# A change to a kernel

A Trainium2 kernel in raw Bass. Each change is traced through the code before it is run; then its result is given, and at the end why.

## The inputs

The reference program's inputs, by name, type and shape:

~~~text
dense_ctx: float32 [512, 16]
ids: int32 [512, 32]
tbl_0: float32 [125000, 64]
tbl_1: float32 [1000, 64]
tbl_2: float32 [12500, 64]
tbl_3: float32 [1000, 64]
tbl_4: float32 [1250, 64]
tbl_5: float32 [12500, 64]
tbl_6: float32 [12500, 64]
tbl_7: float32 [1000, 64]
tbl_8: float32 [12500, 64]
tbl_9: float32 [125000, 64]
tbl_10: float32 [1250, 64]
tbl_11: float32 [1250, 64]
tbl_12: float32 [12500, 64]
tbl_13: float32 [1250, 64]
tbl_14: float32 [1000, 64]
tbl_15: float32 [1000, 64]
tbl_16: float32 [1250, 64]
tbl_17: float32 [125000, 64]
tbl_18: float32 [12500, 64]
tbl_19: float32 [1000, 64]
tbl_20: float32 [1000, 64]
tbl_21: float32 [1250, 64]
tbl_22: float32 [1250, 64]
tbl_23: float32 [12500, 64]
tbl_24: float32 [12500, 64]
tbl_25: float32 [1250, 64]
tbl_26: float32 [1000, 64]
tbl_27: float32 [1000, 64]
tbl_28: float32 [1000, 64]
tbl_29: float32 [1000, 64]
tbl_30: float32 [1250, 64]
tbl_31: float32 [1000, 64]
W_top1: float32 [512, 512]
b_top1: float32 [512]
W_top2: float32 [512, 256]
b_top2: float32 [256]
W_top3: float32 [256, 1]
L0_rec_w: float32 [496, 64, 64]
~~~

## The kernel

This version passes the check below.

~~~python
from contextlib import ExitStack
import numpy as np
import concourse.bass as bass
from concourse import mybir
F32 = mybir.dt.float32
F32R = mybir.dt.float32r
I32 = mybir.dt.int32
U32 = mybir.dt.uint32
ALU = mybir.AluOpType
ACT = mybir.ActivationFunctionType
P = 128
FIELDS = 32
EMB = 64
BATCH = 512
BCH = BATCH // P
DENSE = 16
H1, H2 = 512, 256
N1, N2 = H1 // P, H2 // P
BLOCKS = []
for _x in range(1, FIELDS):
    _ms = list(range((_x + 1) // 2))
    if len(BLOCKS) % 2:
        _last = BLOCKS[-1][1]
        _ms.remove(_last)
        _ms.insert(0, _last)
    BLOCKS += [(_x, _m) for _m in _ms]
NB = len(BLOCKS)
QUADS = NB // 4
ZCH = QUADS // 16
CH = 16
WCH = NB // CH
WCOLS = CH * P
QUADS_PER_W = CH // 4
assert NB == 256 and ZCH * P == FIELDS * (FIELDS - 1) // 2 + DENSE
FIRST = {x: min(n for n, b in enumerate(BLOCKS) if b[0] == x) // 4 for x in range(1, FIELDS)}
LAST = {x: max(n for n, b in enumerate(BLOCKS) if b[0] == x) // 4 for x in range(1, FIELDS)}
def half(n):
    x, m = BLOCKS[n]
    return 2 * m + 1 == x
def z_row(n, r):
    q, c = divmod(n, 4)
    return (q // 16) * P + 32 * c + 2 * (q % 16) + r
ER = 12
XR = 4
RAWR = 3
WSR = 6
AHEAD = 2
L_AHEAD = 2
L_DVE = 10
PREP = {0: -1}
for _x in range(1, FIELDS):
    PREP[_x] = max(-1, FIRST[_x] - AHEAD, LAST.get(_x - XR, -1), PREP[_x - 1])
    assert PREP[_x] < FIRST[_x]
PREPS = {q: [x for x in range(FIELDS) if PREP[x] == q] for q in range(-1, QUADS)}
def dlrm_tower(nc, tables, ids, w, dense, w1, b1, w2, b2, w3, ident, out):
    with ExitStack() as ctx:
        def sb(name, shape, dt=F32):
            return ctx.enter_context(nc.sbuf_tensor(name, shape, dt))
        def ps(name, shape):
            return ctx.enter_context(nc.psum_tensor(name, shape, F32))
        def sem(name):
            return ctx.enter_context(nc.semaphore(name))
        idx = sb("idx", [P, BCH, FIELDS], I32)
        identity = sb("identity", [P, P])
        emb = sb("emb", [P, ER, BCH, 2, EMB])
        eT = sb("eT", [P, FIELDS // 2, BATCH])
        xh = sb("xh", [P, XR, BATCH], F32R)
        xl = sb("xl", [P, XR, BATCH], F32R)
        raw = sb("raw", [P, RAWR, WCOLS])
        ws = sb("ws", [P, WSR, WCOLS], F32R)
        prod = sb("prod", [P, 2, 4, BATCH])
        select = sb("select", [P, 64])
        zT = sb("zT", [P, ZCH, BATCH])
        denseT = sb("denseT", [P, ZCH, BATCH])
        w1s = sb("w1s", [P, ZCH, H1])
        w2s = sb("w2s", [P, N1, H2])
        w3s = sb("w3s", [P, N2])
        b1s = sb("b1s", [P, N1])
        b2s = sb("b2s", [P, N2])
        h1 = prod[:, QUADS % 2, :, :]
        h2 = sb("h2", [P, N2, BATCH])
        y = sb("y", [1, BATCH])
        pu = ps("pu", [P, 4, BATCH])
        pt = ps("pt", [P, 2, BATCH])
        pz = ps("pz", [P, 2, BATCH])
        s_idx = sem("idx_in")
        s_ident = sem("identity_in")
        s_emb = [sem(f"emb_in{x}") for x in range(FIELDS)]
        s_raw = [sem(f"raw_in{i}") for i in range(RAWR)]
        s_mlp = sem("mlp_in")
        zeroed = sem("select_zeroed")
        selected = sem("select_ready")
        wh_ready = sem("w_high_ready")
        wl_dve = sem("w_low_by_vector")
        wl_pool = sem("w_low_by_gpsimd")
        e_twice = sem("e_twice")
        xt_ready = sem("transposed")
        xh_ready = sem("x_high_ready")
        et_ready = sem("eT_ready")
        xl_ready = sem("x_low_ready")
        u_ready = sem("u_ready")
        mult_done = sem("mult_done")
        sum_done = sem("sum_done")
        z_out = sem("z_in_sbuf")
        h1_ready = sem("h1_ready")
        h1_act = sem("h1_by_scalar")
        h1_dve = sem("h1_by_vector")
        h2_ready = sem("h2_ready")
        h2_act = sem("h2_by_scalar")
        h2_dve = sem("h2_by_vector")
        y_ready = sem("y_ready")
        y_out = sem("y_in_sbuf")
        stored = sem("stored")
        block = ctx.enter_context(nc.Block())
        def wl_wait(eng, k):
            if k < L_DVE:
                eng.wait_ge(wl_dve, k + 1)
            else:
                eng.wait_ge(wl_pool, k + 1 - L_DVE)
        @block.sync
        def _(sp):
            sp.dma_start(idx[:], ids).then_inc(s_idx, 16)
            sp.dma_start(identity[:], ident).then_inc(s_ident, 16)
            for k in range(WCH):
                if k >= RAWR:
                    sp.wait_ge(wh_ready, k - RAWR + 1)
                    wl_wait(sp, k - RAWR)
                for h in range(2):
                    sp.dma_start(raw[EMB * h:EMB * (h + 1), k % RAWR, :],
                                 w[:, k * WCOLS:(k + 1) * WCOLS]).then_inc(s_raw[k % RAWR], 16)
                if k == 5:
                    sp.dma_start(denseT[:], dense).then_inc(s_mlp, 16)
                    sp.dma_start(w1s[:], w1).then_inc(s_mlp, 16)
                    sp.dma_start(w2s[:], w2).then_inc(s_mlp, 16)
                    sp.dma_start(w3s[:], w3).then_inc(s_mlp, 16)
                    sp.dma_start(b1s[:], b1).then_inc(s_mlp, 16)
                    sp.dma_start(b2s[:], b2).then_inc(s_mlp, 16)
            sp.wait_ge(y_out, 1)
            sp.dma_start(out, y[:]).then_inc(stored, 16)
            sp.wait_ge(stored, 16)
        def low_part(eng, k, a, b):
            high = ws[EMB:P, k % WSR, a:b]
            return eng.tensor_tensor(high, raw[EMB:P, k % RAWR, a:b], high.bitcast(F32), ALU.subtract)
        @block.gpsimd
        def _(pool):
            pool.wait_ge(s_idx, 16)
            for x in range(FIELDS):
                if x >= ER:
                    pool.wait_ge(xt_ready, x - ER + 1)
                for c in range(BCH):
                    nc.gpsimd.indirect_dma_start(
                        out=emb[:, x % ER, c, 0, :], out_offset=None, in_=tables[x],
                        in_offset=bass.IndirectOffsetOnAxis(ap=idx[:, c, x:x + 1].bitcast(U32), axis=0),
                    ).then_inc(s_emb[x], 16)
            for x in range(FIELDS):
                pool.wait_ge(s_emb[x], 16 * BCH)
            for k in range(L_DVE, WCH):
                pool.wait_ge(wh_ready, k + 1)
                low_part(nc.gpsimd, k, 0, WCOLS).then_inc(wl_pool, 1)
        @block.scalar
        def _(act):
            def split_w(k):
                act.wait_ge(s_raw[k % RAWR], 32 * (k // RAWR + 1))
                if k >= WSR:
                    act.wait_ge(u_ready, 2 * QUADS_PER_W * (k - WSR + 1))
                nc.scalar.copy(ws[:, k % WSR, :], raw[:, k % RAWR, :]).then_inc(wh_ready, 1)
            def twice(x):
                act.wait_ge(s_emb[x], 16 * BCH)
                nc.scalar.copy(emb[:, x % ER, :, 1, :], emb[:, x % ER, :, 0, :]).then_inc(e_twice, 1)
            def prepare(x):
                act.wait_ge(xt_ready, x + 1)
                if x > 0:
                    if x > XR:
                        act.wait_ge(u_ready, 2 * (LAST[x - XR] + 1))
                    nc.scalar.copy(xh[:, x % XR, :], pt[:, x % 2, :]).then_inc(xh_ready, 1)
                h = slice(EMB * (x % 2), EMB * (x % 2) + EMB)
                nc.scalar.copy(eT[h, x // 2, :], pt[h, x % 2, :]).then_inc(et_ready, 1)
            done = 0
            for q in range(-1, QUADS):
                while done < WCH and QUADS_PER_W * (done - L_AHEAD - 1) <= q:
                    split_w(done)
                    done += 1
                for x in PREPS[q]:
                    if x == 0:
                        twice(0)
                    if x + 1 < FIELDS:
                        twice(x + 1)
                    prepare(x)
            act.wait_ge(s_mlp, 6 * 16)
            for n in range(0, N1, 2):
                act.wait_ge(h1_ready, n + 1)
                nc.scalar.activation(h1[:, n, :], pu[:, n, :], ACT.Relu, bias=b1s[:, n:n + 1]).then_inc(h1_act, 1)
            for n in range(0, N2, 2):
                act.wait_ge(h2_ready, n + 1)
                nc.scalar.activation(h2[:, n, :], pt[:, n, :], ACT.Relu, bias=b2s[:, n:n + 1]).then_inc(h2_act, 1)
            act.wait_ge(y_ready, 1)
            nc.scalar.copy(y[:], pz[0:1, 0, :]).then_inc(y_out, 1)
        @block.vector
        def _(dve):
            nc.vector.memset(select[:], 0.0).then_inc(zeroed, 1)
            dve.wait_ge(zeroed, 1)
            nc.vector.memset(select[0:EMB, 30:31], 1.0).then_inc(selected, 1)
            nc.vector.memset(select[EMB:P, 31:32], 1.0).then_inc(selected, 1)
            def split_w(k, part, parts):
                dve.wait_ge(wh_ready, k + 1)
                n = WCOLS // parts
                i = low_part(nc.vector, k, part * n, (part + 1) * n)
                if part == parts - 1:
                    i.then_inc(wl_dve, 1)
            def prepare(x):
                dve.wait_ge(xh_ready, x)
                dve.wait_ge(et_ready, x + 1)
                nc.vector.tensor_tensor(xl[:, x % XR, :], pt[:, x % 2, :], xh[:, x % XR, :].bitcast(F32),
                                        ALU.subtract).then_inc(xl_ready, 1)
            def multiply(n):
                q, a = n // 4, n % 4
                (xa, ma), (xb, mb) = BLOCKS[n], BLOCKS[n + 1]
                dve.wait_ge(u_ready, n // 2 + 1)
                dve.wait_ge(et_ready, xb + 1)
                if q >= 2:
                    dve.wait_ge(sum_done, q - 1)
                if ma == mb:
                    e = eT[:, ma:ma + 1, :].broadcast_to([P, 2, BATCH])
                else:
                    assert mb == ma + 1 or xa == xb
                    e = eT[:, ma:mb + 1:mb - ma, :]
                nc.vector.tensor_tensor(prod[:, q % 2, a:a + 2, :], pu[:, a:a + 2, :], e,
                                        ALU.mult).then_inc(mult_done, 1)
            def z_rows(c):
                if c == 0:
                    dve.wait_ge(s_mlp, 6 * 16)
                dve.wait_ge(sum_done, 16 * (c + 1))
                nc.vector.tensor_tensor(zT[:, c, :], pz[:, c % 2, :], denseT[:, c, :],
                                        ALU.add).then_inc(z_out, 1)
            for k in range(L_AHEAD):
                split_w(k, 0, 1)
            for x in PREPS[-1]:
                if x > 0:
                    prepare(x)
            for q in range(QUADS):
                multiply(4 * q)
                multiply(4 * q + 2)
                for x in PREPS[q]:
                    prepare(x)
                k = q // QUADS_PER_W + L_AHEAD
                if k < L_DVE:
                    split_w(k, q % QUADS_PER_W, QUADS_PER_W)
                if q >= 17 and (q - 17) % 16 == 0:
                    z_rows((q - 17) // 16)
            z_rows(ZCH - 1)
            for n in range(1, N1, 2):
                dve.wait_ge(h1_ready, n + 1)
                nc.vector.tensor_scalar(h1[:, n, :], pu[:, n, :], b1s[:, n:n + 1], 0.0, ALU.add,
                                        ALU.max).then_inc(h1_dve, 1)
            for n in range(1, N2, 2):
                dve.wait_ge(h2_ready, n + 1)
                nc.vector.tensor_scalar(h2[:, n, :], pt[:, n, :], b2s[:, n:n + 1], 0.0, ALU.add,
                                        ALU.max).then_inc(h2_dve, 1)
        @block.tensor
        def _(pe):
            def transpose(x):
                pe.wait_ge(e_twice, x + 1)
                if x >= 2:
                    pe.wait_ge(et_ready, x - 1)
                if x >= 3:
                    pe.wait_ge(xl_ready, x - 2)
                for c in range(BCH):
                    i = nc.tensor.transpose(pt[:, x % 2, c * P:(c + 1) * P],
                                            emb[:, x % ER, c, :, :].rearrange("p t i -> p (t i)"), identity[:])
                i.then_inc(xt_ready, 1)
            def products(q):
                if q % QUADS_PER_W == 0:
                    pe.wait_ge(wh_ready, q // QUADS_PER_W + 1)
                    wl_wait(pe, q // QUADS_PER_W)
                for n in range(4 * q, 4 * q + 4):
                    x, _ = BLOCKS[n]
                    if n % 2 == 0 and q >= 1:
                        pe.wait_ge(mult_done, n // 2 - 1)
                    if n == 0 or BLOCKS[n - 1][0] != x:
                        pe.wait_ge(xh_ready, x)
                        pe.wait_ge(xl_ready, x)
                    k, at = n // CH, n % CH * P
                    weights = ws[:, k % WSR, at:at + P]
                    nc.tensor.matmul(pu[:, n % 4, :], weights, xh[:, x % XR, :], start=True, stop=False)
                    i = nc.tensor.matmul(pu[:, n % 4, :], weights, xl[:, x % XR, :], start=False, stop=True)
                    if n % 2:
                        i.then_inc(u_ready, 1)
            def sums(q):
                c, s = divmod(q, 16)
                pe.wait_ge(mult_done, 2 * q + 2)
                if s == 0 and c >= 2:
                    pe.wait_ge(z_out, c - 1)
                for a in range(4):
                    k = EMB if half(4 * q + a) else P
                    i = nc.tensor.matmul(pz[32 * a:32 * a + 32, c % 2, :], select[0:k, 30 - 2 * s:62 - 2 * s],
                                         prod[0:k, q % 2, a, :], start=(s == 0), stop=(s == 15))
                i.then_inc(sum_done, 1)
            pe.wait_ge(s_ident, 16)
            pe.wait_ge(selected, 2)
            for x in PREPS[-1]:
                transpose(x)
            for q in range(QUADS):
                products(q)
                for x in PREPS[q]:
                    transpose(x)
                if q >= 1:
                    sums(q - 1)
            sums(QUADS - 1)
            pe.wait_ge(s_mlp, 6 * 16)
            pe.wait_ge(z_out, ZCH)
            for n in range(N1):
                for c in range(ZCH):
                    i = nc.tensor.matmul(pu[:, n, :], w1s[:, c, n * P:(n + 1) * P], zT[:, c, :],
                                         start=(c == 0), stop=(c == ZCH - 1))
                i.then_inc(h1_ready, 1)
            for n in range(N2):
                for c in range(N1):
                    if n == 0:
                        pe.wait_ge(h1_dve if c % 2 else h1_act, c // 2 + 1)
                    i = nc.tensor.matmul(pt[:, n, :], w2s[:, c, n * P:(n + 1) * P], h1[:, c, :],
                                         start=(c == 0), stop=(c == N1 - 1))
                i.then_inc(h2_ready, 1)
            for c in range(N2):
                pe.wait_ge(h2_dve if c % 2 else h2_act, c // 2 + 1)
                i = nc.tensor.matmul(pz[0:1, 0, :], w3s[:, c:c + 1], h2[:, c, :],
                                     start=(c == 0), stop=(c == N2 - 1))
            i.then_inc(y_ready, 1)
def kernel(**inputs):
    import concourse.bacc as bacc
    from concourse.bass_utils import run_bass_kernel_spmd
    w = np.asarray(inputs["L0_rec_w"])
    pair = {}
    for i in range(FIELDS - 1):
        for j in range(i + 1, FIELDS):
            pair[i, j] = len(pair)
    order = [pair[2 * m + (0 if half(n) else r), x] for n, (x, m) in enumerate(BLOCKS) for r in range(2)]
    w_blocks = np.ascontiguousarray(w[order].transpose(2, 0, 1).reshape(EMB, NB * P))
    rows = np.zeros(ZCH * P, np.int64)
    dense_rows = []
    for n, (x, m) in enumerate(BLOCKS):
        rows[z_row(n, 0)] = pair[2 * m, x]
        if half(n):
            rows[z_row(n, 1)] = len(pair) + len(dense_rows)
            dense_rows.append(z_row(n, 1))
        else:
            rows[z_row(n, 1)] = pair[2 * m + 1, x]
    w1 = np.asarray(inputs["W_top1"])[rows].reshape(ZCH, P, H1).transpose(1, 0, 2)
    dense = np.zeros((ZCH * P, BATCH), np.float32)
    dense[dense_rows] = np.asarray(inputs["dense_ctx"]).T
    dense = dense.reshape(ZCH, P, BATCH).transpose(1, 0, 2)
    arrays = {
        "ids": np.asarray(inputs["ids"]).reshape(BCH, P, FIELDS).transpose(1, 0, 2),
        "w": w_blocks,
        "dense": dense,
        "w1": w1,
        "b1": np.asarray(inputs["b_top1"]).reshape(N1, P).T,
        "w2": np.asarray(inputs["W_top2"]).reshape(N1, P, H2).transpose(1, 0, 2),
        "b2": np.asarray(inputs["b_top2"]).reshape(N2, P).T,
        "w3": np.asarray(inputs["W_top3"]).reshape(N2, P).T,
        "ident": np.eye(P, dtype=np.float32),
    }
    for f in range(FIELDS):
        arrays[f"tbl_{f}"] = np.asarray(inputs[f"tbl_{f}"])
    arrays = {f"in_{k}": np.ascontiguousarray(v) for k, v in arrays.items()}
    nc = bacc.Bacc("TRN2", target_bir_lowering=False, num_devices=1)
    aps = {k[3:]: nc.dram_tensor(k, v.shape, mybir.dt.from_np(v.dtype), kind="ExternalInput").ap()
           for k, v in arrays.items()}
    out = nc.dram_tensor("out_y", (BATCH, 1), F32, kind="ExternalOutput").ap()
    dlrm_tower(nc, [aps[f"tbl_{f}"] for f in range(FIELDS)], aps["ids"], aps["w"], aps["dense"],
               aps["w1"], aps["b1"], aps["w2"], aps["b2"], aps["w3"], aps["ident"],
               out.rearrange("b o -> o b"))
    r = run_bass_kernel_spmd(nc, [arrays], core_ids=[0])
    return r.results[0]["out_y"]
~~~

## The check

Each version is built for the chip and then run in the instruction-level simulator with its race detector on. The run must end, and the outputs must be finite and agree with the reference within bounds. A version can fail by a data race, a semaphore race, a deadlock, NaN or inf, wrong values, a read of memory that it has not written, or a refusal by the build. The simulator fills memory that was never written with NaN and refuses most reads of bytes that still belong to an earlier tile.

## Change 1, to the kernel above

~~~diff
--- before.py
+++ after.py
@@ -30,28 +30,52 @@
 CH = 16
 WCH = NB // CH
 WCOLS = CH * P
-QUADS_PER_W = CH // 4
+STEPS_PER_W = CH // 4
 assert NB == 256 and ZCH * P == FIELDS * (FIELDS - 1) // 2 + DENSE
-FIRST = {x: min(n for n, b in enumerate(BLOCKS) if b[0] == x) // 4 for x in range(1, FIELDS)}
-LAST = {x: max(n for n, b in enumerate(BLOCKS) if b[0] == x) // 4 for x in range(1, FIELDS)}
+HALVED = 16
+HB = BATCH // 2
+PARTS = [(x, b, HB) for b in (0, HB) for x in range(HALVED)] + [(x, 0, BATCH) for x in range(HALVED, FIELDS)]
+NP = len(PARTS)
+NH = sum(x < HALVED for x, _ in BLOCKS)
+STEPS = [(n, b, HB) for b in (0, HB) for n in range(0, NH, 4)] + [(n, 0, BATCH) for n in range(NH, NB, 4)]
+assert NH == 64
+def part_of(n, b):
+    x = BLOCKS[n][0]
+    return next(j for j, p in enumerate(PARTS) if p[:2] == (x, b))
+FIRST, LAST = {}, {}
+for _t, (_n, _b, _) in enumerate(STEPS):
+    for _i in range(4):
+        FIRST.setdefault(part_of(_n + _i, _b), _t)
+        LAST[part_of(_n + _i, _b)] = _t
+def splits(j):
+    return sum(x > 0 for x, _, _ in PARTS[:j + 1])
 def half(n):
     x, m = BLOCKS[n]
     return 2 * m + 1 == x
 def z_row(n, r):
     q, c = divmod(n, 4)
     return (q // 16) * P + 32 * c + 2 * (q % 16) + r
-ER = 12
+ER = 10
 XR = 4
 RAWR = 3
 WSR = 6
 AHEAD = 2
-L_AHEAD = 2
-L_DVE = 10
+L_AHEAD = 3
+PIECES_PER_STEP = 1
+H_AHEAD = 2
+L_DVE = 9
+L_POOL_FROM = 38
 PREP = {0: -1}
-for _x in range(1, FIELDS):
-    PREP[_x] = max(-1, FIRST[_x] - AHEAD, LAST.get(_x - XR, -1), PREP[_x - 1])
-    assert PREP[_x] < FIRST[_x]
-PREPS = {q: [x for x in range(FIELDS) if PREP[x] == q] for q in range(-1, QUADS)}
+for _j in range(1, NP):
+    PREP[_j] = max(-1, FIRST.get(_j, FIRST.get(_j + 1)) - AHEAD, LAST.get(_j - XR, -1), PREP[_j - 1])
+    assert PREP[_j] < FIRST.get(_j, NB)
+PREPS = {t: [j for j in range(NP) if PREP[j] == t] for t in range(-1, len(STEPS))}
+W_FIRST = [min(t for t, s in enumerate(STEPS) if s[0] // CH == k) for k in range(WCH)]
+W_LAST = [max(t for t, s in enumerate(STEPS) if s[0] // CH == k) for k in range(WCH)]
+Z_LAST = [max(t for t, s in enumerate(STEPS) if s[0] // 64 == c) for c in range(ZCH)]
+L_POOL = {j: [] for j in range(NP)}
+for _k in range(L_DVE, WCH):
+    L_POOL[min(NP - 1, L_POOL_FROM + 2 * (_k - L_DVE))].append(_k)
 def dlrm_tower(nc, tables, ids, w, dense, w1, b1, w2, b2, w3, ident, out):
     with ExitStack() as ctx:
         def sb(name, shape, dt=F32):
@@ -77,7 +101,7 @@
         w3s = sb("w3s", [P, N2])
         b1s = sb("b1s", [P, N1])
         b2s = sb("b2s", [P, N2])
-        h1 = prod[:, QUADS % 2, :, :]
+        h1 = prod[:, len(STEPS) % 2, :, :]
         h2 = sb("h2", [P, N2, BATCH])
         y = sb("y", [1, BATCH])
         pu = ps("pu", [P, 4, BATCH])
@@ -85,8 +109,9 @@
         pz = ps("pz", [P, 2, BATCH])
         s_idx = sem("idx_in")
         s_ident = sem("identity_in")
-        s_emb = [sem(f"emb_in{x}") for x in range(FIELDS)]
+        s_emb = [sem(f"emb_in{j}") for j in range(NP)]
         s_raw = [sem(f"raw_in{i}") for i in range(RAWR)]
+        s_dense = [sem(f"dense_in{c}") for c in range(ZCH)]
         s_mlp = sem("mlp_in")
         zeroed = sem("select_zeroed")
         selected = sem("select_ready")
@@ -117,6 +142,11 @@
                 eng.wait_ge(wl_dve, k + 1)
             else:
                 eng.wait_ge(wl_pool, k + 1 - L_DVE)
+        def u_of(t, i):
+            cols = STEPS[t][2]
+            if cols == HB:
+                return pu[:, (2 * t + i) % 4, :].rearrange("p (n b) -> p n b", n=2)
+            return pu[:, 2 * i:2 * i + 2, :]
         @block.sync
         def _(sp):
             sp.dma_start(idx[:], ids).then_inc(s_idx, 16)
@@ -128,13 +158,16 @@
                 for h in range(2):
                     sp.dma_start(raw[EMB * h:EMB * (h + 1), k % RAWR, :],
                                  w[:, k * WCOLS:(k + 1) * WCOLS]).then_inc(s_raw[k % RAWR], 16)
-                if k == 5:
-                    sp.dma_start(denseT[:], dense).then_inc(s_mlp, 16)
-                    sp.dma_start(w1s[:], w1).then_inc(s_mlp, 16)
-                    sp.dma_start(w2s[:], w2).then_inc(s_mlp, 16)
-                    sp.dma_start(w3s[:], w3).then_inc(s_mlp, 16)
-                    sp.dma_start(b1s[:], b1).then_inc(s_mlp, 16)
-                    sp.dma_start(b2s[:], b2).then_inc(s_mlp, 16)
+                if k >= 4 and (k - 4) % 3 == 0 and (k - 4) // 3 < ZCH:
+                    c = (k - 4) // 3
+                    sp.dma_start(denseT[:, c, :], dense[:, c, :]).then_inc(s_dense[c], 16)
+                if k >= WCH - ZCH:
+                    c = k - (WCH - ZCH)
+                    sp.dma_start(w1s[:, c, :], w1[:, c, :]).then_inc(s_mlp, 16)
+            sp.dma_start(w2s[:], w2).then_inc(s_mlp, 16)
+            sp.dma_start(w3s[:], w3).then_inc(s_mlp, 16)
+            sp.dma_start(b1s[:], b1).then_inc(s_mlp, 16)
+            sp.dma_start(b2s[:], b2).then_inc(s_mlp, 16)
             sp.wait_ge(y_out, 1)
             sp.dma_start(out, y[:]).then_inc(stored, 16)
             sp.wait_ge(stored, 16)
@@ -144,49 +177,53 @@
         @block.gpsimd
         def _(pool):
             pool.wait_ge(s_idx, 16)
-            for x in range(FIELDS):
-                if x >= ER:
-                    pool.wait_ge(xt_ready, x - ER + 1)
-                for c in range(BCH):
+            landed = 0
+            for j, (x, b, n) in enumerate(PARTS):
+                if j >= ER:
+                    pool.wait_ge(xt_ready, j - ER + 1)
+                for c in range(b // P, (b + n) // P):
                     nc.gpsimd.indirect_dma_start(
-                        out=emb[:, x % ER, c, 0, :], out_offset=None, in_=tables[x],
+                        out=emb[:, j % ER, c - b // P, 0, :], out_offset=None, in_=tables[x],
                         in_offset=bass.IndirectOffsetOnAxis(ap=idx[:, c, x:x + 1].bitcast(U32), axis=0),
-                    ).then_inc(s_emb[x], 16)
-            for x in range(FIELDS):
-                pool.wait_ge(s_emb[x], 16 * BCH)
-            for k in range(L_DVE, WCH):
-                pool.wait_ge(wh_ready, k + 1)
-                low_part(nc.gpsimd, k, 0, WCOLS).then_inc(wl_pool, 1)
+                    ).then_inc(s_emb[j], 16)
+                if L_POOL[j]:
+                    for i in range(landed, j + 1):
+                        pool.wait_ge(s_emb[i], 16 * (PARTS[i][2] // P))
+                    landed = j + 1
+                for k in L_POOL[j]:
+                    pool.wait_ge(wh_ready, k + 1)
+                    low_part(nc.gpsimd, k, 0, WCOLS).then_inc(wl_pool, 1)
+                if L_POOL[j] and j < NP - 1:
+                    pool.wait_ge(wl_pool, L_POOL[j][-1] - L_DVE + 1)
         @block.scalar
         def _(act):
             def split_w(k):
                 act.wait_ge(s_raw[k % RAWR], 32 * (k // RAWR + 1))
                 if k >= WSR:
-                    act.wait_ge(u_ready, 2 * QUADS_PER_W * (k - WSR + 1))
+                    act.wait_ge(u_ready, 2 * (W_LAST[k - WSR] + 1))
                 nc.scalar.copy(ws[:, k % WSR, :], raw[:, k % RAWR, :]).then_inc(wh_ready, 1)
-            def twice(x):
-                act.wait_ge(s_emb[x], 16 * BCH)
-                nc.scalar.copy(emb[:, x % ER, :, 1, :], emb[:, x % ER, :, 0, :]).then_inc(e_twice, 1)
-            def prepare(x):
-                act.wait_ge(xt_ready, x + 1)
+            def twice(j):
+                n = PARTS[j][2] // P
+                act.wait_ge(s_emb[j], 16 * n)
+                nc.scalar.copy(emb[:, j % ER, 0:n, 1, :], emb[:, j % ER, 0:n, 0, :]).then_inc(e_twice, 1)
+            def prepare(j):
+                x, b, n = PARTS[j]
+                act.wait_ge(xt_ready, j + 1)
                 if x > 0:
-                    if x > XR:
-                        act.wait_ge(u_ready, 2 * (LAST[x - XR] + 1))
-                    nc.scalar.copy(xh[:, x % XR, :], pt[:, x % 2, :]).then_inc(xh_ready, 1)
+                    if LAST.get(j - XR, -1) >= 0:
+                        act.wait_ge(u_ready, 2 * (LAST[j - XR] + 1))
+                    nc.scalar.copy(xh[:, j % XR, 0:n], pt[:, j % 2, 0:n]).then_inc(xh_ready, 1)
                 h = slice(EMB * (x % 2), EMB * (x % 2) + EMB)
-                nc.scalar.copy(eT[h, x // 2, :], pt[h, x % 2, :]).then_inc(et_ready, 1)
+                nc.scalar.copy(eT[h, x // 2, b:b + n], pt[h, j % 2, 0:n]).then_inc(et_ready, 1)
             done = 0
-            for q in range(-1, QUADS):
-                while done < WCH and QUADS_PER_W * (done - L_AHEAD - 1) <= q:
+            for t in range(-1, len(STEPS)):
+                while done < WCH and (done < H_AHEAD or W_LAST[done - H_AHEAD] <= t):
                     split_w(done)
                     done += 1
-                for x in PREPS[q]:
-                    if x == 0:
-                        twice(0)
-                    if x + 1 < FIELDS:
-                        twice(x + 1)
-                    prepare(x)
-            act.wait_ge(s_mlp, 6 * 16)
+                for j in PREPS[t]:
+                    twice(j)
+                    prepare(j)
+            act.wait_ge(s_mlp, (ZCH + 4) * 16)
             for n in range(0, N1, 2):
                 act.wait_ge(h1_ready, n + 1)
                 nc.scalar.activation(h1[:, n, :], pu[:, n, :], ACT.Relu, bias=b1s[:, n:n + 1]).then_inc(h1_act, 1)
@@ -207,46 +244,51 @@
                 i = low_part(nc.vector, k, part * n, (part + 1) * n)
                 if part == parts - 1:
                     i.then_inc(wl_dve, 1)
-            def prepare(x):
-                dve.wait_ge(xh_ready, x)
-                dve.wait_ge(et_ready, x + 1)
-                nc.vector.tensor_tensor(xl[:, x % XR, :], pt[:, x % 2, :], xh[:, x % XR, :].bitcast(F32),
+            def prepare(j):
+                n = PARTS[j][2]
+                dve.wait_ge(xh_ready, splits(j))
+                dve.wait_ge(et_ready, j + 1)
+                nc.vector.tensor_tensor(xl[:, j % XR, 0:n], pt[:, j % 2, 0:n], xh[:, j % XR, 0:n].bitcast(F32),
                                         ALU.subtract).then_inc(xl_ready, 1)
-            def multiply(n):
-                q, a = n // 4, n % 4
+            def multiply(t, i):
+                n, b, cols = STEPS[t]
+                n, pair = n + 2 * i, 2 * t + i
                 (xa, ma), (xb, mb) = BLOCKS[n], BLOCKS[n + 1]
-                dve.wait_ge(u_ready, n // 2 + 1)
-                dve.wait_ge(et_ready, xb + 1)
-                if q >= 2:
-                    dve.wait_ge(sum_done, q - 1)
+                dve.wait_ge(u_ready, pair + 1)
+                dve.wait_ge(et_ready, part_of(n + 1, b) + 1)
+                if t >= 2:
+                    dve.wait_ge(sum_done, t - 1)
                 if ma == mb:
-                    e = eT[:, ma:ma + 1, :].broadcast_to([P, 2, BATCH])
+                    e = eT[:, ma:ma + 1, b:b + cols].broadcast_to([P, 2, cols])
                 else:
-                    assert mb == ma + 1 or xa == xb
-                    e = eT[:, ma:mb + 1:mb - ma, :]
-                nc.vector.tensor_tensor(prod[:, q % 2, a:a + 2, :], pu[:, a:a + 2, :], e,
+                    e = eT[:, ma:mb + 1:mb - ma, b:b + cols]
+                nc.vector.tensor_tensor(prod[:, t % 2, 2 * i:2 * i + 2, 0:cols], u_of(t, i), e,
                                         ALU.mult).then_inc(mult_done, 1)
             def z_rows(c):
-                if c == 0:
-                    dve.wait_ge(s_mlp, 6 * 16)
-                dve.wait_ge(sum_done, 16 * (c + 1))
+                dve.wait_ge(s_dense[c], 16)
+                dve.wait_ge(sum_done, Z_LAST[c] + 1)
                 nc.vector.tensor_tensor(zT[:, c, :], pz[:, c % 2, :], denseT[:, c, :],
                                         ALU.add).then_inc(z_out, 1)
-            for k in range(L_AHEAD):
-                split_w(k, 0, 1)
-            for x in PREPS[-1]:
-                if x > 0:
-                    prepare(x)
-            for q in range(QUADS):
-                multiply(4 * q)
-                multiply(4 * q + 2)
-                for x in PREPS[q]:
-                    prepare(x)
-                k = q // QUADS_PER_W + L_AHEAD
-                if k < L_DVE:
-                    split_w(k, q % QUADS_PER_W, QUADS_PER_W)
-                if q >= 17 and (q - 17) % 16 == 0:
-                    z_rows((q - 17) // 16)
+            for j in PREPS[-1]:
+                if j == 1:
+                    split_w(0, 0, 1)
+                if PARTS[j][0] > 0:
+                    prepare(j)
+            pieces = [(k, i) for k in range(1, L_DVE) for i in range(STEPS_PER_W)]
+            done = 0
+            for t in range(len(STEPS)):
+                multiply(t, 0)
+                multiply(t, 1)
+                for j in PREPS[t]:
+                    if PARTS[j][0] > 0:
+                        prepare(j)
+                while done < len(pieces) and (W_FIRST[pieces[done][0]] <= t + L_AHEAD
+                                              or done < PIECES_PER_STEP * (t + 1)):
+                    split_w(*pieces[done], STEPS_PER_W)
+                    done += 1
+                for c in range(ZCH - 1):
+                    if t == Z_LAST[c] + 2:
+                        z_rows(c)
             z_rows(ZCH - 1)
             for n in range(1, N1, 2):
                 dve.wait_ge(h1_ready, n + 1)
@@ -258,55 +300,61 @@
                                         ALU.max).then_inc(h2_dve, 1)
         @block.tensor
         def _(pe):
-            def transpose(x):
-                pe.wait_ge(e_twice, x + 1)
-                if x >= 2:
-                    pe.wait_ge(et_ready, x - 1)
-                if x >= 3:
-                    pe.wait_ge(xl_ready, x - 2)
-                for c in range(BCH):
-                    i = nc.tensor.transpose(pt[:, x % 2, c * P:(c + 1) * P],
-                                            emb[:, x % ER, c, :, :].rearrange("p t i -> p (t i)"), identity[:])
+            def transpose(j):
+                pe.wait_ge(e_twice, j + 1)
+                if j >= 2:
+                    pe.wait_ge(et_ready, j - 1)
+                    if splits(j - 2):
+                        pe.wait_ge(xl_ready, splits(j - 2))
+                for c in range(PARTS[j][2] // P):
+                    i = nc.tensor.transpose(pt[:, j % 2, c * P:(c + 1) * P],
+                                            emb[:, j % ER, c, :, :].rearrange("p t i -> p (t i)"), identity[:])
                 i.then_inc(xt_ready, 1)
-            def products(q):
-                if q % QUADS_PER_W == 0:
-                    pe.wait_ge(wh_ready, q // QUADS_PER_W + 1)
-                    wl_wait(pe, q // QUADS_PER_W)
-                for n in range(4 * q, 4 * q + 4):
-                    x, _ = BLOCKS[n]
-                    if n % 2 == 0 and q >= 1:
-                        pe.wait_ge(mult_done, n // 2 - 1)
-                    if n == 0 or BLOCKS[n - 1][0] != x:
-                        pe.wait_ge(xh_ready, x)
-                        pe.wait_ge(xl_ready, x)
-                    k, at = n // CH, n % CH * P
-                    weights = ws[:, k % WSR, at:at + P]
-                    nc.tensor.matmul(pu[:, n % 4, :], weights, xh[:, x % XR, :], start=True, stop=False)
-                    i = nc.tensor.matmul(pu[:, n % 4, :], weights, xl[:, x % XR, :], start=False, stop=True)
-                    if n % 2:
-                        i.then_inc(u_ready, 1)
-            def sums(q):
-                c, s = divmod(q, 16)
-                pe.wait_ge(mult_done, 2 * q + 2)
+            def products(t):
+                n0, b, cols = STEPS[t]
+                if t in W_FIRST:
+                    pe.wait_ge(wh_ready, n0 // CH + 1)
+                    wl_wait(pe, n0 // CH)
+                for i in range(2):
+                    free = 2 * t + i + 1 - (4 if cols == HB else 2)
+                    if free > 0:
+                        pe.wait_ge(mult_done, free)
+                    for a in range(2):
+                        n = n0 + 2 * i + a
+                        j = part_of(n, b)
+                        if FIRST[j] == t:
+                            pe.wait_ge(xh_ready, splits(j))
+                            pe.wait_ge(xl_ready, splits(j))
+                        k, at = n // CH, n % CH * P
+                        weights = ws[:, k % WSR, at:at + P]
+                        u = u_of(t, i)[:, a, :]
+                        nc.tensor.matmul(u, weights, xh[:, j % XR, 0:cols], start=True, stop=False)
+                        mm = nc.tensor.matmul(u, weights, xl[:, j % XR, 0:cols], start=False, stop=True)
+                    mm.then_inc(u_ready, 1)
+            def sums(t):
+                n0, b, cols = STEPS[t]
+                c, s = divmod(n0 // 4, 16)
+                pe.wait_ge(mult_done, 2 * t + 2)
                 if s == 0 and c >= 2:
                     pe.wait_ge(z_out, c - 1)
                 for a in range(4):
-                    k = EMB if half(4 * q + a) else P
-                    i = nc.tensor.matmul(pz[32 * a:32 * a + 32, c % 2, :], select[0:k, 30 - 2 * s:62 - 2 * s],
-                                         prod[0:k, q % 2, a, :], start=(s == 0), stop=(s == 15))
+                    k = EMB if half(n0 + a) else P
+                    i = nc.tensor.matmul(pz[32 * a:32 * a + 32, c % 2, b:b + cols],
+                                         select[0:k, 30 - 2 * s:62 - 2 * s],
+                                         prod[0:k, t % 2, a, 0:cols], start=(s == 0), stop=(s == 15))
                 i.then_inc(sum_done, 1)
             pe.wait_ge(s_ident, 16)
             pe.wait_ge(selected, 2)
-            for x in PREPS[-1]:
-                transpose(x)
-            for q in range(QUADS):
-                products(q)
-                for x in PREPS[q]:
-                    transpose(x)
-                if q >= 1:
-                    sums(q - 1)
-            sums(QUADS - 1)
-            pe.wait_ge(s_mlp, 6 * 16)
+            for j in PREPS[-1]:
+                transpose(j)
+            for t in range(len(STEPS)):
+                products(t)
+                for j in PREPS[t]:
+                    transpose(j)
+                if t >= 1:
+                    sums(t - 1)
+            sums(len(STEPS) - 1)
+            pe.wait_ge(s_mlp, (ZCH + 4) * 16)
             pe.wait_ge(z_out, ZCH)
             for n in range(N1):
                 for c in range(ZCH):
~~~

### Trace

1. Hunks in order.
 - Constants: `STEPS`, `PARTS`, `FIRST`, `LAST`, `PREP`, `W_FIRST`, `W_LAST`, `Z_LAST` and `L_POOL` replace the quad tables. `ER` goes 12 to 10, `L_AHEAD` 2 to 3, `L_DVE` 10 to 9, and `H_AHEAD = 2` is new.
 - Buffers: `h1` aliases `prod` by `len(STEPS) % 2`. `s_emb` has NP entries and `s_dense` is new.
 - `u_of`: a half-width pair takes one `pu` bank, a full pair takes two.
 - sync: dense in four DMAs, w1 in four, the rest after the loop.
 - gpsimd: gathers per part, with low-part work interleaved.
 - scalar: `split_w` paced by `W_LAST[done - H_AHEAD]`; `twice` and `prepare` per part.
 - vector: `prepare`, `multiply`, `z_rows`, and low pieces paced by `W_FIRST`.
 - tensor: `transpose`, `products` and `sums` per step or part; the half-width sums write `pz` columns b:b+256.

2. Tables. Blocks of x < 16 number 2(1+...+7)+8 = 64, so `assert NH == 64` holds. `STEPS` has 16 steps with b=0 (t 0..15), 16 with b=256 (t 16..31) and 48 full ones (t 32..79). `PARTS` has 16+16+16 = 48 entries. With b=0, FIRST is 0,0,0,1,1,2,3,4,5,6,7,9,10,12,14 for parts 1..15, and LAST is 0,0,0,1,2,2,3,4,6,7,8,10,12,13,15.

3. `PREP`: parts 0..4 at -1; 5 and 6 at 0; 7 at 1; 8 at 2; 9 at 3; 10 at 4; 11 at 5; 12 at 7; 13 at 8; 14 at 10; 15 at 12; 16..18 at 14; 19 at max(14, LAST[15]=15) = 15, below FIRST 16; 20 at 15; 21 at 16, below 17. The asserts hold here. Part 16 (x=0) takes its value through `FIRST.get(_j + 1)`.

4. `pu` reuse. Can a pair overwrite a bank still being multiplied? Pair p of half width uses bank p%4, last held by pair p-4; `free = 2 * t + i + 1 - 4` waits for p-3 multiplies, which includes p-4. At the seam, pair 64 takes banks 0 and 1 and waits for 63, covering pairs 60 and 61. Pair 65 takes banks 2 and 3 and waits for 64, covering 62 and 63. This closes. Two products share a bank, and the second `start=True` clears the bits of the whole bank; the Trainium skill (PSUM page) says that only bits are cleared, not data. The first product's two matmuls are already issued, and matmuls complete in program order, so its sum stands.

5. `pz`: t=0 opens columns 0:256 and t=15 stops it; t=16 opens columns 256:512 with `start=True`. The earlier half is finished by then and is not accumulated again. This closes.

6. `xh` slot for part 20: `LAST.get(16, -1)` is -1, so no wait on `u_ready` is issued, yet slot 0 was read by part 12. Is anything ordering it? Part 19 on the same in-order ScalarE waited for `u_ready` 2*(15+1)=32, beyond LAST[12]=10. This closes.

7. `pt` and `emb`. `transpose(j)` waits for `et_ready` j-1 and `xl_ready` splits(j-2), so both readers of that bank are done. The vector engine's read waits for `et_ready` j+1, after the scalar reads of the same bank. A gather into slot j%10 waits for `xt_ready` j-9, the transpose of part j-10. Both close.

8. Weight chunks. Chunks 0..3 are used in both passes. `W_FIRST` for 0..3 is 0, 4, 8, 12. Since `W_LAST` takes the max over all steps with `s[0] // CH == k`, chunk 0 has t 0..3 and 16..19, so `W_LAST[0]` = 19, then 23, 27, 31. For k>=4, `W_FIRST` = 16+4k and `W_LAST` = 19+4k.

9. Scalar pacing: `while done < WCH and (done < H_AHEAD or W_LAST[done - H_AHEAD] <= t): split_w(done)`. At t=-1 chunks 0 and 1 are split. For done=2 the condition is `W_LAST[0] <= t`, that is 19 <= t. So `wh_ready` gets its third increment only in the scalar program's iteration 19. Who needs it earlier?

10. Tensor: `products(8)` has 8 in `W_FIRST` and does `pe.wait_ge(wh_ready, n0 // CH + 1)`, with n0=32, so value 3. Could ScalarE reach iteration 19 without step 8? At its iteration 8 it runs `prepare(13)`, which waits for `xt_ready` 14. PE issues transpose 13 after `products(8)` in its own stream. ScalarE waits for PE and PE waits for ScalarE.

11. Vector may block sooner. The pieces start at chunk 1. At t=0, `done < 1` gives one piece. At t=1, `W_FIRST[1]` = 4 <= 4, so the other three are issued. At t=4, `done < PIECES_PER_STEP * (t + 1)` is 4 < 5, so `split_w(2, 0, 4)` waits for `wh_ready` 3. VectorE stops there with `mult_done` = 10. PE goes on: `products(5)` needs 8, `sums(4)` needs 10, `products(6)` needs 9 and 10, and all are met. Transpose 11 at t=5 needs `xl_ready` for part 9, prepared at t=3. Then `sums(5)` needs `mult_done` 12 and stops PE in iteration 6.

12. ScalarE passes part 11 and reaches t=7, `prepare(12)`, waiting for `xt_ready` 13. PE never issues transpose 12, because it is held in iteration 6. Nothing else increments `wh_ready`: the only `.then_inc(wh_ready, 1)` is in scalar `split_w`. The cycle is scalar on tensor, tensor on vector, vector on scalar. It does not depend on timing.

13. Does a fault come before the stall? Up to t=6, `multiply` waits for `et_ready` of the pair's later part; `eT` rows of fields 2m and 2m+1 are at most x, and prepared. Raw slots: chunk 3 waits for `wh_ready` 1 and `wl_dve` 1, chunk 4 for 2 and 2; both are met and ordered. `dense[:, c, :]` lands under its own semaphore. For the build, `u_of` in a half step is [P, 2, 256], matching `prod[..., 0:cols]` and `e`; each matmul output stays in one bank of 2 KiB. `emb` shrinks. Semaphores grow by 16+4, to below 100. No refusal or race is seen.

14. Later places: `L_POOL` first holds chunk 9 at part 38. It is never reached. `z_rows` is not reached either.

15. Weighing: the `W_LAST[done - H_AHEAD]` pacing counts the return of chunks 0..3 in the second half pass, so chunk 2 is withheld until scalar iteration 19 while steps 4 to 8 need it. This is certain on every schedule and is met first. The forecast is a deadlock.

Verdict before the run: it deadlocks (chance of passing: 2 in 100).

### Result

The version deadlocked.

~~~text
DeadlockException: Deadlock detected!
simulate(): machine quiescent with 30 timeline(s) still parked — deadlock:
  Core 0: DVE waits for ACT, ACT waits for PE, PE waits for DVE.
  Core 0: DVE is stuck at I-1034 (TensorTensor, kernel.py:176): w_high_ready (Sem160) is 2 and must be >= 3. ACT I-767 (TensorCopy, kernel.py:204) would add 1, but comes 48 instructions after I-694, where ACT is stuck; 13 more instructions would ad
~~~

## Trying a fix

Steps 9, 11 and 12 found it: `w_high_ready` is 2, DVE's chunk-2 piece needs 3, and ACT I-767 comes 48 instructions after stuck I-694. The message is cut. Chunks 4 to 8 slip likewise; the repair must match the piece rate without outrunning slot or raw release.

~~~diff
--- before.py
+++ after.py
@@ -63,5 +63,5 @@
 L_AHEAD = 3
 PIECES_PER_STEP = 1
-H_AHEAD = 2
+H_AHEAD = 1
 L_DVE = 9
 L_POOL_FROM = 38
@@ -218,5 +218,5 @@
             done = 0
             for t in range(-1, len(STEPS)):
-                while done < WCH and (done < H_AHEAD or W_LAST[done - H_AHEAD] <= t):
+                while done < WCH and STEPS_PER_W * (done - 1) <= t + H_AHEAD:
                     split_w(done)
                     done += 1
~~~

Chunk k is split at iteration 4k-5, one before VectorE's first piece at 4(k-1) at the earliest. For k >= 6 that is exactly `W_LAST[k - WSR]`, whose products need only earlier ScalarE iterations; raw slots are released earlier too, and GpSimd's chunks 9 to 15 arrive before later gathers are needed. The margin is one step, so a miscount would deadlock again. The unreached second half pass, `z_rows` and tower could hide another fault, but their counts close. Chance of passing: 88 in 100.

The patched version passed the check.

The run confirms that all 16 chunks are split, low parts formed and slots reused without deadlock or race, and the tower ends within bounds; no chip ran it. The patch cures the fault, adds no wait and keeps the half passes. It gives up a condition read from `W_LAST`: `STEPS_PER_W * (done - 1)` assumes `PIECES_PER_STEP = 1`, so the two belong together. Chunk 3 slipped too: iteration 23 against step 8. "Chunk k is split at iteration 4k-5" fails for chunk 0, split at -1. "A miscount would deadlock again" is too strong: a split one iteration later would still come before every wait of ScalarE that depends on it, since in step 12 a VectorE stopped at step 4 holds ScalarE only at iteration 7. A split one iteration earlier would deadlock at chunk 6: in iteration 18 it would wait for `products(19)`, and PE first needs part 24, which ScalarE doubles later in that iteration.

## Why change 1 failed

The rule comes from the code: each engine's program is in order and only ScalarE's `split_w` raises `wh_ready`, so a split must stand in its program ahead of any wait that depends on a consumer of that split. Before the change each chunk had one pass: ScalarE split chunk k at quad 4(k-3) for k from 3 on, and chunks 0 to 2 before quad 0. VectorE first asked for chunks 2 to 9 at quad 4(k-2). A chip would hang too (not run); the Trainium skill's page on debugging hangs names unsatisfiable semaphore waits as a cause.

The trace in hindsight. Steps 9, 11 and 12 decided it and hold. Step 10 named a slower route to the same stall, and step 11 corrected which engine stops first. The first run confirms the cycle of three engines. It did not reach the seam of step 4 or the second half pass of steps 5, 6 and 8; the run of the patched version did, with those lines unchanged, and passed. It also ran the `L_POOL` and `z_rows` code that step 14 left unreached. No step rested on left-out lines.

To carry over. When a loop is reordered so that some chunks are used in more than one pass, recheck every producer paced by a chunk's last use: compare the step at which it produces each chunk with the first step at which any engine waits for that chunk, and see whether the producer can reach its step while that engine is held.
